# A change to a kernel

A Trainium2 kernel in raw Bass. Each change is traced through the code before it is run; then its result is given, and at the end why.

## The inputs

From the reference program:

~~~python
kernel_name = 'mk_adj_preln_d2_adj_128_b20718'
_drawn_inputs = setup_inputs
def setup_inputs(seed: int = 0):
    np.random.seed(seed)
    _w = jnp.asarray
    def _rec_inputs():
        import jax
        import jax.numpy as jnp
        _gk = jax.random.key(seed)
        x = -0.0005207 + 1.001 * jax.random.normal(jax.random.fold_in(_gk, 1), (8192, 128), jnp.float32)
        _a = jax.random.bernoulli(jax.random.fold_in(_gk, 2), 0.000488281, (8192, 8192))
        _a = jnp.logical_or(_a, jnp.swapaxes(_a, -1, -2))
        _a = jnp.logical_or(_a, jnp.eye(8192, dtype=bool))
        _af = _a.astype(jnp.float32)
        adj = _af
        return x, adj
    x, adj = _rec_inputs()
    def _L0_gnn_setup():
        import jax, jax.numpy as jnp
        import numpy as np
        N = 16384
        U = 128
        AVG_DEGREE = 32
        key = jax.random.key(seed)
        kx, ka, kw = jax.random.split(key, 3)
        x = jax.random.normal(kx, (N, U), dtype=jnp.float32)
        adj = (jax.random.uniform(ka, (N, N)) < AVG_DEGREE / N).astype(jnp.float32)
        W = jax.random.normal(kw, (U, U), dtype=jnp.float32) * 0.05
        b = jnp.zeros((U,), dtype=jnp.float32)
        return {'x': x, 'adj': adj, 'W': W, 'b': b}
    _L0_gnn_all = _L0_gnn_setup()
    _L0_gnn_in = {k: v for k, v in _L0_gnn_all.items() if k in ('W', 'b', )}
    del _L0_gnn_all
    def _L1_gnn_setup():
        import jax, jax.numpy as jnp
        import numpy as np
        N = 8192
        D_IN = 128
        D_OUT = 128
        key = jax.random.key(seed)
        k1, k2, k3, k4 = jax.random.split(key, 4)
        x = jax.random.normal(k1, (N, D_IN), dtype=jnp.float32)
        adj = jax.random.uniform(k2, (N, N), dtype=jnp.float32)
        W = jax.random.normal(k3, (D_OUT, D_IN), dtype=jnp.float32) * (1.0 / np.sqrt(D_IN))
        b = jax.random.normal(k4, (D_OUT,), dtype=jnp.float32) * 0.01
        return {'x': x, 'adj': adj, 'W': W, 'b': b}
    _L1_gnn_all = _L1_gnn_setup()
    _L1_gnn_in = {k: v for k, v in _L1_gnn_all.items() if k in ('W', 'b', )}
    del _L1_gnn_all
    return {
        "x": x,
        "adj": adj,
        "L0_gnn_W": _L0_gnn_in["W"],
        "L0_gnn_b": _L0_gnn_in["b"],
        "L1_gnn_W": _L1_gnn_in["W"],
        "L1_gnn_b": _L1_gnn_in["b"],
    }
def setup_inputs(seed=0):
    import zlib
    import numpy as np
    out = dict(_drawn_inputs(seed))
    spreads = {'L0_gnn_b': (0.0, 0.1)}
    factors = {'L1_gnn_b': 25.821}
    for name, (base, spread) in spreads.items():
        noise = np.random.default_rng([zlib.crc32(name.encode()), seed]).standard_normal(out[name].shape)
        drawn = base * np.exp(spread * noise) if base else spread * noise
        out[name] = jnp.asarray(drawn.astype(out[name].dtype))
    for name, factor in factors.items():
        out[name] = (out[name] * factor).astype(out[name].dtype)
    return out
~~~

## The kernel

This version passes the check below. Parts that the changes do not touch are left out, as marked.

~~~python
import numpy as np
import concourse.bass as bass
from concourse import mybir
from contextlib import ExitStack
F32 = mybir.dt.float32
I32 = mybir.dt.int32
ALU = mybir.AluOpType
ACT = mybir.ActivationFunctionType
AX = mybir.AxisListType
F16 = mybir.dt.float16
E4 = mybir.dt.float8e4
E5 = mybir.dt.float8e5
U8 = mybir.dt.uint8
U32 = mybir.dt.uint32
U16 = mybir.dt.uint16
P = 128
N = 8192
D = 128
NB = N // P
CW = 512
CB = CW // P
NC = N // CW
TB = 4
TC = NB // TB
RING = 4
# ... lines 26 to 28 left out
UB = 2 * TB
UC = NB // UB
WORDS = CW // 4
GB = 2
GC = UC // GB
GT = GB * UB // TB
MARK_RING = 8
TILE = TB * CW
MARK = 16.0
# ... lines 38 to 44 left out
NORM_PARTS = [16, 16, 32]
H_PART = 8
SUM_BOUND = 93000.0
# ... lines 48 to 53 stand in the diff
SIGMOID_AFTER = 8
GATE_AFTER = 10
HIGH_AFTER = 11
# ... lines 57 to 59 left out
EARLY_OUT_LAG = 2
# ... lines 61 to 63 left out
def second_pieces(n):
# ... lines 65 to 67 left out
    units = list(range(first // 2, UC))
    return [(tuple(units[a:a + 2]), a == 0 and first % 2 == 1) for a in range(0, len(units), 2)]
class Piece:
    def __init__(self, step, n, units, half):
        self.step, self.n, self.units, self.half = step, n, units, half
    def blocks(self):
        for g, u in enumerate(self.units):
            for k in range(TB if self.half and g == 0 else 0, UB):
                yield u * UB + k, g, k
PIECES = [Piece(k, n, units, half) for k, n in enumerate(SECOND_ORDER) for units, half in second_pieces(n)]
# ... lines 78 to 80 left out
def project_blocks():
    sizes = [sum(len(list(piece.blocks())) for piece in PIECES if piece.step == k) for k in range(2 * NC)]
# ... lines 83 to 91 left out
    def link(ins):
        ins.then_inc(step, 1)
        count[0] = count[0] + 1
        dve.wait_ge(step, count[0])
# ... lines 96 to 98 left out
def rsqrt(nc, link, v, r, a):
    link(nc.vector.tensor_scalar(r.bitcast(I32), v.bitcast(I32), 1, None, ALU.logical_shift_right))
    link(nc.vector.tensor_scalar(r.bitcast(I32), r.bitcast(I32), -1.0, MAGIC, ALU.mult, ALU.add))
    for _ in range(3):
        link(nc.vector.scalar_tensor_tensor(a, r, -0.5, r, ALU.mult, ALU.mult))
        link(nc.vector.tensor_tensor(a, a, v, ALU.mult))
        link(nc.vector.scalar_tensor_tensor(r, a, 1.5, r, ALU.add, ALU.mult))
def norm_scales(nc, link, stats, total, var, rstd, tmp):
    st = stats.rearrange("p (j s) -> p j s", s=6)
    tot = total.rearrange("p (j s) -> p j s", s=2)
    link(nc.vector.tensor_tensor(tot, st[:, :, 1:3], st[:, :, 4:6], ALU.add))
    link(nc.vector.tensor_tensor(tmp, st[:, :, 1], st[:, :, 4], ALU.subtract))
    link(nc.vector.scalar_tensor_tensor(tmp, tmp, 0.25, tmp, ALU.mult, ALU.mult))
    link(nc.vector.scalar_tensor_tensor(var, tot[:, :, 1], 1.0 / D, tmp, ALU.mult, ALU.add))
    link(nc.vector.tensor_scalar(var, var, EPS, None, ALU.add))
    rsqrt(nc, link, var, rstd, tmp)
class GeneralSignals:
    def __init__(self, sem):
        self.x_in = [sem(f"g_x_in{q}") for q in range(4)]
        self.tile_in = [sem(f"g_tile_in{s}") for s in range(RING)]
        self.tile_mm, self.tile_red, self.degstep = sem("g_tile_mm"), sem("g_tile_red"), sem("g_degstep")
        self.degacc_done, self.own_ready = sem("g_degacc_done"), sem("g_own_ready")
        self.nT_ready, self.z_done, self.zb_ready = sem("g_nT_ready"), sem("g_z_done"), sem("g_zb_ready")
        self.sig_ready, self.node_ready, self.gated = sem("g_sig_ready"), sem("g_node_ready"), sem("g_gated")
        self.xch_in = [sem("g_xch_in0"), sem("g_xch_in1")]
        self.xn_ready = sem("g_xn_ready")
        self.xn_out = [sem("g_xn_out0"), sem("g_xn_out1")]
        self.stat_done, self.scale_step, self.rs_done = sem("g_stat_done"), sem("g_scale_step"), sem("g_rs_done")
        self.stats_ready, self.xb_ready, self.out_ready = sem("g_stats_ready"), sem("g_xb_ready"), sem("g_out_ready")
        self.out_done = [sem("g_out_done0"), sem("g_out_done1")]
        self.neigh_done, self.ln_stat, self.ln_step = sem("g_neigh_done"), sem("g_ln_stat"), sem("g_ln_step")
        self.ln_ready, self.h_ready, self.deg_done = sem("g_ln_ready"), sem("g_h_ready"), sem("g_deg_done")
# ... lines 131 to 138 stand in the diff
            return ctx.enter_context(nc.sbuf_tensor(name, shape, dt))
        def pb(name):
# ... lines 141 to 150 stand in the diff
        bits = sb("bits", [P, NC * UC * WORDS], U32)
        marks = sb("marks", [P, MARK_RING * TILE], U8)
        unused = sb("unused", [P, TILE], U8)
        kept_marks = sb("kept_marks", [P, KEPT * CB * CW], U8)
        w_sb = sb("w_sb", [P, 2 * D])
        b_sb = sb("b_sb", [P, 2 * D])
        ident = sb("ident", [P, P])
        ident8 = sb("ident8", [P, P], E4)
        ones = sb("ones", [P, P])
        ones16 = sb("ones16", [P, 1], F16)
        count16 = sb("count16", [P, CW], F16)
        first_row = sb("first_row", [P, 1])
        stats = sb("stats", [P, NB * 6])
        mv = sb("mv", [P, NB * 2])
        var = sb("var", [P, NB])
        rstd = sb("rstd", [P, NB])
        tmp = sb("tmp", [P, NB])
        nmr = sb("nmr", [P, NB])
        deg = sb("deg", [P, NB])
        dinv = sb("dinv", [P, NB])
# ... lines 171 to 177 stand in the diff
        alpha = sb("alpha", [P, 1])
        nT = sb("nT", [P, 2 * CW])
        stage = sb("stage", [P, CW])
        zb = sb("zb", [P, CW])
        sig = sb("sig", [P, CW])
        y = sb("y", [P, CW])
        xch = sb("xch", [P, 2 * CW])
# ... lines 185 to 190 stand in the diff
        degtile = xch[:, CW:2 * CW]
        acc_ps = [pb("acc0_ps"), pb("acc1_ps")]
        early_ps = pb("early_ps")
        kept_ps = [pb(f"kept{n}_ps") for n in range(KEPT)]
        z_ps = pb("z_ps")
        misc_ps = pb("misc_ps")
        deg_ps, differ_ps, scol_ps, wsum_ps = misc_ps[:, 0:CB], misc_ps[:, CB:CB + 1], misc_ps[:, 8:9], misc_ps[:, D:2 * D]
# ... lines 198 to 203 stand in the diff
        ln_stat, ln_step, ln_ready = sem("ln_stat"), sem("ln_step"), sem("ln_ready")
        hy_ready, hhi_ready, h_ready = sem("hy_ready"), sem("hhi_ready"), sem("h_ready")
        marked, counted, tile_mm = sem("marked"), sem("counted"), sem("tile_mm")
        pack4_ready, pack2_ready, bits_ready = sem("pack4_ready"), sem("pack2_ready"), sem("bits_ready")
# ... lines 208 to 211 left out
        nT_ready, z_done, zb_ready, sig_ready = sem("nT_ready"), sem("z_done"), sem("zb_ready"), sem("sig_ready")
# ... lines 213 to 216 left out
        dinv_step, gated, xn_ready, stat_done, scale_step, rs_done, stats_ready = (
            sem("dinv_step"), sem("gated"), sem("xn_ready"), sem("stat_done"), sem("scale_step"), sem("rs_done"), sem("stats_ready"))
        xch_in, xn_out, out_done = ([sem(f"xch_in{q}") for q in range(2)], [sem(f"xn_out{q}") for q in range(2)],
                                    [sem(f"out_done{q}") for q in range(2)])
        y2_ready, hi2_ready, node2_ready = sem("y2_ready"), sem("hi2_ready"), sem("node2_ready")
        xb_ready, out_ready = sem("xb_ready"), sem("out_ready")
# ... lines 223 to 226 left out
        kept_v = kept_marks[:, :].bitcast(U32).rearrange("p (n q w) -> p n q w", n=KEPT, q=CB)
# ... lines 228 to 231 left out
        def lo_of(node, j, n=1):
            return node[:, (NB + j) * D:(NB + j + n) * D]
        def b3(ap):
            return ap.rearrange("p (j d) -> p j d", d=D)
        def bias(which):
            return b_sb[:, which * D:(which + 1) * D].unsqueeze(1).to_broadcast([P, CB, D])
        def half(buf, par):
            return buf[:, par * CW:(par + 1) * CW]
        def slot(i):
            return ring[:, (i % RING) * TILE:(i % RING + 1) * TILE]
        def mark_tile(g):
            return marks[:, (g % MARK_RING) * TILE:(g % MARK_RING + 1) * TILE]
# ... lines 244 to 249 stand in the diff
        def branch(eng, fast, general):
            eng.wait_ge(flag_ready, 1)
            found = eng.value_load(flag[0:1, 0:1], min_val=0, max_val=1)
# ... lines 253 to 264 left out
        def _(sp):
            def load_x(a, n, arrived):
                sp.dma_start(b3(node_b[:, a * D:(a + n) * D]), x_v[:, a:a + n, :]).then_inc(arrived, 16)
            def load_tile(g):
# ... lines 269 to 286 stand in the diff
            for k, n in enumerate(SECOND_ORDER):
                par = k % 2
                if k >= 2:
                    sp.wait_ge(xn_ready, k - 1)
                sp.dma_start(b3(half(xch, par)), x_v[:, n * CB:(n + 1) * CB, :]).then_inc(xch_in[par], 16)
                if n >= KEPT:
                    sp.wait_ge(part_out, 16 * (n - KEPT + 1))
                    before = [k2 for k2, n2 in enumerate(SECOND_ORDER) if n2 >= KEPT and PART_RANK[n2] == PART_RANK[n] - PART_SLOTS]
# ... lines 295 to 309 stand in the diff
                for p in range(3):
                    def body(turn, least):
                        first = least == 0
                        for par in range(2):
                            c = turn * 2 + par
                            for i in range(TC):
                                g = c * TC + i + NC * TC * p
                                if not (p == 0 and first and par == 0 and i < RING):
                                    sp.wait_ge(G.tile_mm, g - RING + 1)
                                    if p == 0 or (p == 1 and first and par == 0 and i < RING):
                                        sp.wait_ge(G.tile_red, g - RING + 1)
                                sp.dma_start(slot(i), adj_t[bass.ds(c * TC + i, 1), :, :].rearrange("o p n -> p (o n)")
                                             ).then_inc(G.tile_in[i % RING], 16)
                    chunks(sp, body)
            branch(sp, lambda: sp.wait_ge(flag_ready, 1), general)
        @block.gpsimd
        def _(pool):
            nc.gpsimd.memset(ident[:, :], 0.0).then_inc(ident_zero, 1)
            pool.wait_ge(ident_zero, 1)
            nc.gpsimd.affine_select(out=ident[:, :], in_=ident[:, :], compare_op=ALU.not_equal, fill=1.0, base=0,
                                    pattern=[[-1, P]], channel_multiplier=1).then_inc(ident_set, 1)
            for part in range(NB // H_PART):
                pool.wait_ge(hy_ready, part + 1)
                nc.gpsimd.tensor_scalar(hi_of(node_a16, part * H_PART, H_PART), blocks(node_b, part * H_PART, H_PART),
# ... lines 334 to 338 left out
            def general():
                def body(turn, least):
                    for par in range(2):
# ... lines 342 to 346 left out
                        nc.gpsimd.tensor_copy(half(own, par), blocks(node_a, c * CB, CB)).then_inc(G.own_ready, 1)
# ... lines 348 to 350 left out
        def _(pe):
            def settle():
                pe.sem_inc(settled, 1)
            def project(t, w):
                pe.wait_ge(nT_ready, t + 1)
                if t > 2 * NC:
                    pe.wait_ge(out_ready, t - 2 * NC)
# ... lines 358 to 386 left out
            pe.wait_ge(w_in, 64)
            for c in range(NC):
                kept = [(n, q) for q in range(CB) for n in range(2 if c == 2 else KEPT)] if c >= 2 else []
                kept_at = KEPT_AFTER[:len(kept)]
                done = 0
                for i in range(TC):
# ... lines 393 to 399 stand in the diff
                        j = i * TB + q
                        byte = m[:, q * CW:(q + 1) * CW].bitcast(E4)
                        nc.tensor.matmul(acc_ps[c % 2][:, :], hi_of(node_a16, j), byte, start=(j == 0), stop=False)
                        last = nc.tensor.matmul(acc_ps[c % 2][:, :], lo_of(node_a16, j), byte, start=False, stop=(j == NB - 1))
# ... lines 404 to 411 left out
                    last.then_inc(tile_mm, 1)
# ... lines 413 to 418 left out
                    if c >= 1 and i == PROJECT_AFTER:
                        project(c - 1, w_sb[:, 0:D])
                    if c >= 2 and i == PROJECT_AFTER:
                        degree_columns(c - 2)
                    while done < len(kept) and kept_at[done] == i:
                        if done == 0:
# ... lines 425 to 427 left out
                        last = kept_block(c, *kept[done])
                        done += 1
                        if done == len(kept):
                            last.then_inc(kept_used, 1)
            for m, piece in enumerate(PIECES):
                k = piece.step
                second = k < NC
                n = piece.n
# ... lines 436 to 442 stand in the diff
                if first_of_step and k >= 2:
                    pe.wait_ge(nT_ready, NC + k - 1)
                settle()
                piece_blocks = list(piece.blocks())
                if first_of_step:
                    of_step = 0
                for at, (j, g, k8) in enumerate(piece_blocks):
# ... lines 450 to 456 left out
                    byte = slot(m).bitcast(U8)[:, o:o + CW]
                    opens = first_of_step and at == 0 and not (second and n < KEPT)
# ... lines 459 to 461 left out
                    if of_step == PROJECT_BLOCK[k]:
                        project(NC + k - 1, w_sb[:, 0:D] if k <= NC else w_sb[:, D:2 * D])
# ... lines 464 to 469 left out
            project(3 * NC - 1, w_sb[:, D:2 * D])
            def general():
                def g_project(t, par, p, first):
                    pe.wait_ge(G.nT_ready, t + 1)
                    if not (first and p == 0):
                        pe.wait_ge(G.zb_ready, t)
                    w = w_sb[:, 0:D] if p < 2 else w_sb[:, D:2 * D]
# ... lines 477 to 488 left out
                for p in range(3):
                    h = node_b if p == 1 else node_a
                    def body(turn, least):
                        first = least == 0
                        for par in range(2):
                            c = turn * 2 + par
                            t = c + NC * p
                            for i in range(TC):
                                pe.wait_ge(G.tile_in[i % RING], 16 * (t * (TC // RING) + i // RING + 1))
# ... lines 498 to 501 left out
                                for q in range(TB):
                                    j = i * TB + q
                                    last = nc.tensor.matmul(acc_ps[par][:, :], h[:, j * D:(j + 1) * D], slot(i)[:, q * CW:(q + 1) * CW],
                                                            start=(j == 0), stop=(j == NB - 1 and p < 2))
                                last.then_inc(G.tile_mm, 1)
# ... lines 507 to 514 left out
                                last.then_inc(G.neigh_done, 1)
                    chunks(pe, body)
                g_project(3 * NC - 1, 1, 2, False)
# ... lines 518 to 523 stand in the diff
                for j in range(first, first + H_PART):
                    last = nc.scalar.activation(blocks(node_b, j, 1), blocks(node_b, j, 1), ACT.Relu,
                                                bias=nmr[:, j:j + 1], scale=rstd[:, j:j + 1])
                last.then_inc(hy_ready, 1)
            def sums_out(t):
                act.wait_ge(tile_mm, (t + 1) * TC)
                if t >= 2:
                    act.wait_ge(z_done, t - 1)
                nc.scalar.mul(half(nT, t % 2), acc_ps[t % 2][:, :], 1 / (ONE * H_SCALE)).then_inc(nT_ready, 1)
            def early_out(c):
                act.wait_ge(tile_mm, c * TC + c - 1)
# ... lines 535 to 544 left out
            def high_part(c):
                act.wait_ge(yn_ready, c + 1)
                nc.scalar.mul(hi_of(node_b16, c * CB, CB), y[:, :], -1 / LO).then_inc(hi_ready, 1)
# ... lines 548 to 563 stand in the diff
                        sigmoid(c - 1)
                    if c >= 1 and i == HIGH_AFTER:
                        high_part(c - 1)
                    done = (g - EARLY_OUT_LAG) // (TC + 1)
                    if KEPT <= done < NC and done * (TC + 1) + EARLY_OUT_LAG == g:
                        early_out(done)
# ... lines 570 to 573 left out
            for k, n in enumerate(SECOND_ORDER):
# ... lines 575 to 588 left out
                act.wait_ge(xn_ready, k + 1)
                act.dma_start(xn_v[:, n * CB:(n + 1) * CB, :], b3(half(xnew, par))).then_inc(xn_out[par], 16)
            def store_out(n):
                act.wait_ge(out_ready, n + 1)
                act.dma_start(out_v[:, n * CB:(n + 1) * CB, :], b3(half(xnew, n % 2))).then_inc(out_done[n % 2], 16)
            for n in range(NC):
                act.wait_ge(slot_used, FIRST_PIECE[NC + n + 1])
                act.wait_ge(z_done, 2 * NC + n - 1)
# ... lines 597 to 602 stand in the diff
                    act.wait_ge(out_done[par], 16 * NC // 2)
            def general():
                for q in range(4):
# ... lines 606 to 610 left out
                for p in range(3):
                    def body(turn, least):
                        first = least == 0
                        for par in range(2):
                            c = turn * 2 + par
                            t = c + NC * p
                            if p == 1 and not first:
                                act.wait_ge(G.xn_ready, c - 1)
                            if p == 2 and first:
                                act.wait_ge(G.xn_ready, NC - 1 + par)
                            if p == 2 and not first:
                                act.wait_ge(G.xb_ready, c - 1)
                            if p == 2 and first and par == 0:
                                act.wait_ge(G.xn_out[0], 16 * NC // 2)
                                act.wait_ge(G.xn_out[1], 16 * NC // 2)
                            if p > 0:
                                src = x_v if p == 1 else xn_v
                                act.dma_start(b3(half(xch, par)), src[:, bass.ds(c * CB, CB), :]).then_inc(G.xch_in[par], 16)
                            if p == 2:
                                act.wait_ge(G.neigh_done, c + 1)
                            else:
                                act.wait_ge(G.tile_mm, TC * (t + 1))
                            nc.scalar.copy(half(nT, par), acc_ps[par][:, :]).then_inc(G.nT_ready, 1)
# ... lines 634 to 636 left out
                            if p == 1:
# ... lines 638 to 643 left out
                                act.wait_ge(G.xn_ready, c + 1)
                                act.dma_start(xn_v[:, bass.ds(c * CB, CB), :], b3(half(xnew, par))).then_inc(G.xn_out[par], 16)
                            if p == 2:
                                act.wait_ge(G.out_ready, c + 1)
                                act.dma_start(out_v[:, bass.ds(c * CB, CB), :], b3(half(xnew, par))).then_inc(G.out_done[par], 16)
# ... lines 649 to 653 left out
        def _(dve):
            def norm(sems, arrived, part, a, n, scale):
# ... lines 656 to 661 left out
                dve.wait_ge(stat, part + 1)
                link = chain(dve, step, (SCALE_STEPS + 1) * part)
# ... lines 664 to 667 left out
            def first_norm(part):
                norm((ln_stat, ln_step, ln_ready), x_in[part], part, sum(NORM_PARTS[:part]), NORM_PARTS[part], H_SCALE)
            def h_low(part):
                dve.wait_ge(hhi_ready, part + 1)
                nc.vector.tensor_tensor(lo_of(node_a16, part * H_PART, H_PART), blocks(node_b, part * H_PART, H_PART),
                                        hi_of(node_a16, part * H_PART, H_PART), ALU.subtract).then_inc(h_ready, 1)
            def mark(g):
                dve.wait_ge(tile_in[g % RING], 16 * (g // RING + 1))
                if g >= MARK_RING:
                    dve.wait_ge(tile_mm, g - MARK_RING + 1)
                nc.vector.tensor_scalar(mark_tile(g), slot(g), 1.0, MARK, ALU.is_equal, ALU.mult).then_inc(marked, 1)
# ... lines 679 to 685 stand in the diff
                dve.wait_ge(pack4_ready, r + 1)
                p4 = pack4.rearrange("p (g h w) -> p g h w", g=GB, h=2)
                nc.vector.scalar_tensor_tensor(pack2.rearrange("p (g w) -> p g w", g=GB), p4[:, :, 0, :], 2, p4[:, :, 1, :],
# ... lines 689 to 694 left out
            def count_one(c, step):
                link = chain(dve, count_step, COUNT_STEPS * c + step)
                src = bits[:, c * UC * WORDS:(c + 1) * UC * WORDS]
                a, b, n4, n2, n1 = count_a, count_b, 4 * WORDS, 2 * WORDS, WORDS
                def fields(to, of, shift, mask):
                    if shift:
                        link(nc.vector.tensor_scalar(to, of, shift, mask, ALU.logical_shift_right, ALU.bitwise_and))
                    else:
                        link(nc.vector.tensor_scalar(to, of, mask, None, ALU.bitwise_and))
                def plus(to, of, z, op=ALU.add):
                    link(nc.vector.tensor_tensor(to.bitcast(U16), of.bitcast(U16), z.bitcast(U16), op))
# ... lines 706 to 728 left out
            def count_columns(c):
                if c > 0:
                    dve.wait_ge(dcol_done, c)
                nc.vector.tensor_scalar(count16[:, :], count_a[:, 0:WORDS].bitcast(U8), 1.0, None, ALU.mult, ALU.add,
                                        accum_out=one_count[:, c:c + 1]).then_inc(counted16, 1)
            def degrees(c):
                dve.wait_ge(dcol_done, c + 1)
                nc.vector.tensor_scalar(deg[:, c * CB:(c + 1) * CB], deg_ps, 1.0, None, ALU.add).then_inc(deg_done, 1)
# ... lines 737 to 744 left out
            def add_bias(t):
# ... lines 746 to 748 left out
                nc.vector.tensor_tensor(b3(zb[:, :]), b3(z_ps[:, :]), bias(0), ALU.add).then_inc(zb_ready, 1)
            def scale_z(c):
                dve.wait_ge(zb_ready, c + 1)
                s4 = s_row[:, :].unsqueeze(1).to_broadcast([P, CB, D])
                nc.vector.tensor_tensor(b3(y[:, :]), b3(zb[:, :]), s4, ALU.mult).then_inc(zs_ready, 1)
# ... lines 754 to 761 left out
            def feature_scales():
                link = chain(dve, bound_step, 0)
                dve.wait_ge(wsum_done, 1)
                link(nc.vector.tensor_scalar(wsq, wsum_ps, 1e-30, None, ALU.add))
                rsqrt(nc, link, wsq, bound, wtmp)
                link(nc.vector.tensor_tensor(bound, bound, wsq, ALU.mult))
                link(nc.vector.scalar_tensor_tensor(wtmp, b_sb[:, 0:D], -1.0, b_sb[:, 0:D], ALU.mult, ALU.max))
                link(nc.vector.scalar_tensor_tensor(bound, bound, SUM_BOUND, wtmp, ALU.mult, ALU.add))
                link(nc.vector.tensor_scalar(bound, bound, 1e-18, None, ALU.max))
                link(nc.vector.tensor_scalar(bound.bitcast(I32), bound.bitcast(I32), 0x7F800000, None, ALU.bitwise_and))
                nc.vector.tensor_scalar(s_row[:, :].bitcast(I32), bound.bitcast(I32), -1.0, float((127 + 127 + 14) << 23),
                                        ALU.mult, ALU.add).then_inc(s_ready, 1)
                dve.wait_ge(s_ready, 1)
            def scale_back():
# ... lines 776 to 778 left out
                nc.vector.tensor_scalar(alpha[:, :].bitcast(I32), alpha[:, :].bitcast(I32), -1.0,
                                        float((127 + 127 + ONE_LOG) << 23), ALU.mult, ALU.add).then_inc(alpha_ready, 1)
            nc.vector.memset(ones[:, :], 1.0).then_inc(ones_set, 1)
            nc.vector.memset(ones16[:, :], 1.0).then_inc(ones_set, 1)
            nc.vector.memset(first_row[:, :], 0.0).then_inc(row_zero, 1)
# ... lines 784 to 798 stand in the diff
                        pack_last(r - 1)
                    if i % GT == GT - 1:
                        pack_half(r)
                    if c == 0 and i == 9:
                        dve.wait_ge(w_in, 64)
                        nc.vector.tensor_tensor(wsq, w_sb[:, 0:D], w_sb[:, 0:D], ALU.mult).then_inc(wsq_ready, 1)
# ... lines 805 to 827 left out
            def unpack(m):
                piece = PIECES[m]
                if m >= RING:
                    dve.wait_ge(slot_used, m - RING + 1)
                to = slot(m).bitcast(U32).rearrange("p (g k w) -> p g k w", g=GB, k=UB)
                a, n = piece.units[0], len(piece.units)
                for k in range(UB):
                    skip = 1 if piece.half and k < TB else 0
# ... lines 836 to 841 left out
            def own_node(m, piece, last):
# ... lines 843 to 845 left out
                to = slot(m).bitcast(E4)
                three = to[:, first:first + 3 * (CW + P)].rearrange("p (q w) -> p q w", q=3)[:, :, 0:P]
                fourth = to[:, first + 3 * (CW + P):first + 3 * (CW + P) + P]
                nc.vector.tensor_tensor(three, three, ident8[:, :].unsqueeze(1).to_broadcast([P, 3, P]), ALU.add, saturate=False)
                nc.vector.tensor_tensor(fourth, fourth, ident8[:, :], ALU.add, saturate=False).then_inc(unpacked, 1)
            def sums_in(k):
                n, par = SECOND_ORDER[k], k % 2
                dve.wait_ge(slot_used, FIRST_PIECE[k + 1])
                if n < KEPT:
                    nc.vector.tensor_scalar(half(nT, par), kept_ps[n][:, :], alpha[:, 0:1], None, ALU.mult).then_inc(nT_ready, 1)
                else:
                    dve.wait_ge(part_in[PART_RANK[n] % PART_SLOTS], 16 * (PART_RANK[n] // PART_SLOTS + 1))
                    nc.vector.scalar_tensor_tensor(half(nT, par), acc_ps[par][:, :], alpha[:, 0:1], part_slot(n),
                                                   ALU.mult, ALU.add).then_inc(nT_ready, 1)
            def finish_second(k):
                n, par, t = SECOND_ORDER[k], k % 2, NC + k
                xn = half(xnew, par)
# ... lines 863 to 866 left out
                dve.wait_ge(xch_in[par], 16 * (k // 2 + 1))
                if k >= 2:
                    dve.wait_ge(xn_out[par], 16 * (k // 2))
                nc.vector.tensor_tensor(xn, half(xch, par), zb[:, :], ALU.add).then_inc(xn_ready, 1)
                dve.wait_ge(xn_ready, k + 1)
# ... lines 872 to 878 left out
                            var[:, 0:CB], rstd[:, 0:CB], tmp[:, 0:CB])
                nc.vector.scalar_tensor_tensor(rstd[:, 0:CB], rstd[:, 0:CB], H_SCALE, dinv[:, n * CB:(n + 1) * CB],
                                               ALU.mult, ALU.mult).then_inc(rs_done, 1)
# ... lines 882 to 887 stand in the diff
                nc.vector.tensor_tensor(b3(half(xch, par)), b3(half(xch, par)), bias(1), ALU.add).then_inc(xb_ready, 1)
            def finish_third(n):
                par = n % 2
                dve.wait_ge(z_done, 2 * NC + n + 1)
                dve.wait_ge(xb_ready, n + 1)
                if n < 2:
                    dve.wait_ge(xn_out[par], 16 * NC // 2)
# ... lines 895 to 897 left out
                for b in range(CB):
                    o = par * CW + b * D
                    last = nc.vector.scalar_tensor_tensor(xnew[:, o:o + D], z_ps[:, b * D:(b + 1) * D],
# ... lines 901 to 916 stand in the diff
            for step in range(COUNT_STEPS):
                count_one(NC - 1, step)
# ... lines 919 to 923 left out
            unpack(RING - 1)
            low_part(NC - 1)
            made = RING
            for k in range(2 * NC):
# ... lines 928 to 935 left out
                while made < min(len(PIECES), FIRST_PIECE[k + 1] + RING - 1):
                    if made == FIRST_PIECE[NC]:
                        dve.wait_ge(ident8_set, 1)
                    unpack(made)
                    made += 1
# ... lines 941 to 950 stand in the diff
            def general():
                for q in range(4):
                    norm((G.ln_stat, G.ln_step, G.ln_ready), G.x_in[q], q, q * 16, 16, 1.0)
                for p in range(3):
                    def body(turn, least):
                        first = least == 0
                        for par in range(2):
                            c = turn * 2 + par
                            t = c + NC * p
                            if p == 0:
                                acc = half(degacc, par)
                                for i in range(TC):
                                    g = c * TC + i
                                    dve.wait_ge(G.tile_in[i % RING], 16 * (c * (TC // RING) + i // RING + 1))
                                    if i == 0 and not first:
                                        dve.wait_ge(G.dcol_done, c - 1)
                                    til = slot(i).rearrange("p (q n) -> p n q", q=TB)
                                    nc.vector.tensor_reduce(acc if i == 0 else degtile, til, AX.X, ALU.add).then_inc(G.tile_red, 1)
                                    dve.wait_ge(G.tile_red, g + 1)
                                    if i > 0:
                                        last = nc.vector.tensor_tensor(acc, acc, degtile, ALU.add)
                                        last.then_inc(G.degacc_done if i == TC - 1 else G.degstep, 1)
                                        if i < TC - 1:
                                            dve.wait_ge(G.degstep, c * (TC - 2) + i)
                                dve.wait_ge(G.z_done, c + 1)
                                nc.vector.tensor_tensor(b3(zb[:, :]), b3(z_ps[:, :]), bias(0), ALU.add).then_inc(G.zb_ready, 1)
                                dve.wait_ge(G.dcol_done, c + 1)
                                nc.vector.tensor_scalar(deg[:, bass.ds(c * CB, CB)], deg_ps, 1.0, None, ALU.add).then_inc(G.deg_done, 1)
# ... lines 979 to 981 left out
                            zb3, z3, x_c, xn = b3(zb[:, :]), b3(z_ps[:, :]), half(xch, par), half(xnew, par)
                            dve.wait_ge(G.z_done, t + 1)
                            if p == 1:
                                nc.vector.tensor_tensor(zb3, z3, bias(0), ALU.add).then_inc(G.zb_ready, 1)
# ... lines 986 to 988 left out
                                dve.wait_ge(G.xch_in[par], 16 * turn + 16)
                                if not first:
                                    dve.wait_ge(G.xn_out[par], 16 * turn)
                                nc.vector.tensor_tensor(xn, x_c, zb[:, :], ALU.add).then_inc(G.xn_ready, 1)
                                dve.wait_ge(G.xn_ready, c + 1)
# ... lines 994 to 1007 left out
                            else:
                                dd = dinv[:, bass.ds(c * CB, CB)].unsqueeze(2).to_broadcast([P, CB, D])
                                nc.vector.tensor_tensor(zb3, z3, dd, ALU.mult).then_inc(G.zb_ready, 1)
                                dve.wait_ge(G.zb_ready, t + 1)
                                dve.wait_ge(G.xch_in[par], 16 * (NC // 2 + turn + 1))
                                if first:
                                    dve.wait_ge(G.xn_out[par], 16 * (NC // 2))
                                else:
                                    dve.wait_ge(G.out_done[par], 16 * turn)
                                nc.vector.tensor_tensor(b3(xn), b3(x_c), bias(1), ALU.add).then_inc(G.xb_ready, 1)
                                dve.wait_ge(G.xb_ready, c + 1)
                                nc.vector.tensor_tensor(xn, xn, zb[:, :], ALU.add).then_inc(G.out_ready, 1)
                    chunks(dve, body)
                    if p == 0:
# ... lines 1022 to 1029 left out
                        link(nc.vector.tensor_tensor(dinv[:, :], dinv[:, :], tmp[:, :], ALU.add))
            branch(dve, lambda: dve.wait_ge(flag_ready, 1), general)
def kernel(x, adj, L0_gnn_W, L0_gnn_b, L1_gnn_W, L1_gnn_b):
    import concourse.bacc as bacc
    from concourse.bass_utils import run_bass_kernel_spmd
# ... lines 1035 to 1041 stand in the diff
        "w1t": np.ascontiguousarray(np.asarray(L1_gnn_W).T),
# ... lines 1043 to 1049 stand in the diff
~~~

## The check

Each version is built for the chip and then run in the instruction-level simulator with its race detector on. The run must end, and the outputs must be finite and agree with the reference within bounds. A version can fail by a data race, a semaphore race, a deadlock, NaN or inf, wrong values, a read of memory that it has not written, or a refusal by the build. The simulator fills memory that was never written with NaN and refuses most reads of bytes that still belong to an earlier tile. The race detector takes semaphore waits and drains, with what follows from them, as order. Queue order serves between TensorE's matmuls and transposes, except in the row-tile case below; on another engine it does not order a compute instruction's write after an earlier compute instruction's read, whatever the distance. It also counts as data races, when nothing orders them, two engines on one PSUM bank and 32-partition quadrant, reads included; two matmuls from different row tiles of one tiling mode into one bank and quadrant; and two Pool instructions in which different Q7 cores both read or both write the same 16 partitions, the cores being counted from each operand's start partition. A wait on an engine's compute instruction covers its earlier compute instructions. Most reads of SBUF or PSUM bytes last written under another tensor's name are refused, padding included.

## Change 1, to the kernel above

~~~diff
--- before.py
+++ after.py
@@ -48,6 +48,17 @@
 KEPT = 3
 KEPT_AFTER = (4, 5, 5, 6, 7, 7, 8, 9, 9, 10, 11, 11)
 COUNT_STEPS = 11
+ACT_MARKED = [0, 1, 2, 3, 4, 5, 7, 9, 11, 13] + [TC + i for i in range(1, TC, 2)] + [g for g in range(2 * TC, 5 * TC) if g % 4 == 3]
+LATE = list(range(TC)) + ACT_MARKED[10:]
+LATE_STEP = 3
+H_BEFORE = {1: (0, 1), 4: (2,), 5: (3,), 6: (4,), 8: (5,), 10: (6,), 12: (7,)}
+def marked_upto(g):
+    return sum(h not in ACT_MARKED for h in range(g + 1))
+def act_marked_upto(g):
+    return sum(h in ACT_MARKED for h in range(g + 1))
+def signed_upto(g):
+    return sum(h not in LATE for h in range(g + 1))
+SIGNED = signed_upto(NC * TC - 1)
 SUMS_OUT_AFTER = 2
 PROJECT_AFTER = 4
 BIAS_AFTER = 7
@@ -131,8 +142,8 @@
         self.dcol_done, self.dinv_step = sem("g_dcol_done"), sem("g_dinv_step")
 def program(nc, x, adj, w0, b0, w1t, b1, out):
     adj_t = adj.rearrange("(t p) n -> t p n", p=P)
-    x_v = x.rearrange("(j p) d -> p j d", p=P)
-    out_v = out.rearrange("(j p) d -> p j d", p=P)
+    x_v = x.rearrange("p (j d) -> p j d", d=D)
+    out_v = out.rearrange("p (j d) -> p j d", d=D)
     ctx = ExitStack()
     with ctx:
         def sb(name, shape, dt=F32):
@@ -141,10 +152,10 @@
             return ctx.enter_context(nc.psum_tensor(name, [P, CW], F32))
         def sem(name):
             return ctx.enter_context(nc.semaphore(name))
-        xn_dram = nc.dram_tensor("xn_scratch", [N, D], F32, kind="Internal").ap()
+        xn_dram = nc.dram_tensor("xn_scratch", [P, NB * D], F32, kind="Internal").ap()
         part_dram = nc.dram_tensor("part_scratch", [(NC - KEPT) * P, CW], F32, kind="Internal").ap()
         part_v = part_dram.rearrange("(c p) n -> c p n", p=P)
-        xn_v = xn_dram.rearrange("(j p) d -> p j d", p=P)
+        xn_v = xn_dram.rearrange("p (j d) -> p j d", d=D)
         node_a = sb("node_a", [P, NB * D])
         node_b = sb("node_b", [P, NB * D])
         ring = sb("ring", [P, RING * TILE])
@@ -171,7 +182,8 @@
         nz_count = sb("nz_count", [P, NC * TC])
         nz_chunk = sb("nz_chunk", [P, NC])
         one_count = sb("one_count", [P, NC])
-        differ = sb("differ", [P, NC])
+        differ = sb("differ", [P, NC + len(LATE)])
+        late_one = sb("late_one", [P, len(LATE)])
         flag_f = sb("flag_f", [P, 1])
         flag = sb("flag", [P, 1], I32)
         s_row = sb("s_row", [P, D])
@@ -185,6 +197,7 @@
         xnew = sb("xnew", [P, 2 * CW])
         count_a, count_b = sb("count_a", [P, 2 * CW], U32), sb("count_b", [P, 2 * CW], U32)
         pack4, pack2 = xnew[:, :].bitcast(U32), xch[:, 0:CW].bitcast(U32)
+        late_junk = count_a[:, 0:TILE // 4].bitcast(U8)
         wsq, bound, wtmp = stage[:, 0:D], stage[:, D:2 * D], stage[:, 2 * D:3 * D]
         parts_in = marks[:, :].bitcast(F32)
         degacc, own = parts_in[:, 0:2 * CW], parts_in[:, 2 * CW:4 * CW]
@@ -198,6 +211,7 @@
         G = GeneralSignals(sem)
         x_in = [sem(f"x_in{u}") for u in range(len(NORM_PARTS))]
         w_in = sem("w_in")
+        act_marked, late_in, late_counted, late_ones = sem("act_marked"), [sem("late_in0"), sem("late_in1")], sem("late_counted"), sem("late_ones")
         tile_in = [sem(f"tile_in{s}") for s in range(RING)]
         ones_set, ident_zero, ident_set, ident8_set, row_zero = (
             sem("ones_set"), sem("ident_zero"), sem("ident_set"), sem("ident8_set"), sem("row_zero"))
@@ -244,6 +258,8 @@
         def part_slot(n):
             q = PART_RANK[n] % PART_SLOTS
             return parts_in[:, q * CW:(q + 1) * CW]
+        def late_slot(e):
+            return parts_in[:, (e % 2) * TILE:(e % 2 + 1) * TILE]
         def unpack_bit(dst, src, k):
             shift = ALU.logical_shift_left if BIT[k] < MARK_BIT else ALU.logical_shift_right
             return nc.vector.tensor_scalar(dst, src, abs(MARK_BIT - BIT[k]), MARK_WORD, shift, ALU.bitwise_and)
@@ -269,18 +285,19 @@
                 sp.dma_start(slot(g), adj_t[g, :, :]).then_inc(tile_in[g % RING], 16)
             load_x(0, NORM_PARTS[0], x_in[0])
             load_tile(0)
-            sp.dma_start(w_sb[:, 0:D], w0).then_inc(w_in, 16)
-            sp.dma_start(w_sb[:, D:2 * D], w1t).then_inc(w_in, 16)
-            sp.dma_start(b_sb[:, 0:D], b0.to_broadcast([P, D])).then_inc(w_in, 16)
-            sp.dma_start(b_sb[:, D:2 * D], b1.to_broadcast([P, D])).then_inc(w_in, 16)
             load_x(NORM_PARTS[0], NORM_PARTS[1], x_in[1])
             load_tile(1)
+            load_x(NORM_PARTS[0] + NORM_PARTS[1], NORM_PARTS[2], x_in[2])
             load_tile(2)
-            load_x(NORM_PARTS[0] + NORM_PARTS[1], NORM_PARTS[2], x_in[2])
             load_tile(3)
             for g in range(RING, NC * TC):
-                sp.wait_ge(marked, g - RING + 1)
-                sp.wait_ge(counted, g - RING + 1)
+                had = g - RING
+                if had in ACT_MARKED:
+                    sp.wait_ge(act_marked, act_marked_upto(had))
+                else:
+                    sp.wait_ge(marked, marked_upto(had))
+                if had not in LATE:
+                    sp.wait_ge(counted, signed_upto(had))
                 load_tile(g)
             sp.wait_ge(tile_mm, NC * TC)
             sp.wait_ge(bits_ready, NC * GC)
@@ -295,15 +312,22 @@
                     if before:
                         sp.wait_ge(nT_ready, NC + before[0] + 1)
                     sp.dma_start(part_slot(n), part_v[n - KEPT, :, :]).then_inc(part_in[PART_RANK[n] % PART_SLOTS], 16)
-            for n in range(NC):
-                par = n % 2
-                if n < 2:
-                    sp.wait_ge(xn_ready, NC - 1 + n)
-                    sp.wait_ge(xn_out[0], 16 * NC // 2)
-                    sp.wait_ge(xn_out[1], 16 * NC // 2)
-                else:
-                    sp.wait_ge(out_ready, n - 1)
-                sp.dma_start(b3(half(xch, par)), xn_v[:, n * CB:(n + 1) * CB, :]).then_inc(xch_in[par], 16)
+            def load_node(n):
+                sp.dma_start(b3(half(xch, n % 2)), xn_v[:, n * CB:(n + 1) * CB, :]).then_inc(xch_in[n % 2], 16)
+            for n in range(2):
+                sp.wait_ge(xn_ready, NC - 1 + n)
+                sp.wait_ge(xn_out[0], 16 * NC // 2)
+                sp.wait_ge(xn_out[1], 16 * NC // 2)
+                load_node(n)
+            sp.wait_ge(nT_ready, 2 * NC)
+            for n in range(NC - 2):
+                for e in range(n * LATE_STEP, min((n + 1) * LATE_STEP, len(LATE))):
+                    if e >= 2:
+                        sp.wait_ge(late_counted, e - 1)
+                        sp.wait_ge(late_ones, e - 1)
+                    sp.dma_start(late_slot(e), adj_t[LATE[e], :, :]).then_inc(late_in[e % 2], 16)
+                sp.wait_ge(out_ready, n + 1)
+                load_node(n + 2)
             def general():
                 for q in range(4):
                     load_x(q * 16, 16, G.x_in[q])
@@ -393,7 +417,10 @@
                     g = c * TC + i
                     if c == 0 and i % 2 == 0:
                         pe.wait_ge(h_ready, i // 2 + 1)
-                    pe.wait_ge(marked, g + 1)
+                    if g in ACT_MARKED:
+                        pe.wait_ge(act_marked, act_marked_upto(g))
+                    else:
+                        pe.wait_ge(marked, marked_upto(g))
                     settle()
                     m = mark_tile(g)
                     for q in range(TB):
@@ -436,7 +463,7 @@
                 first_of_step, last_of_step = m == FIRST_PIECE[k], m + 1 == FIRST_PIECE[k + 1]
                 into = kept_ps[n] if second and n < KEPT else acc_ps[k % 2]
                 node, low = (node_b16, E5) if second else (node_a16, E4)
-                if k == NC + 6 and first_of_step:
+                if k == NC + 14 and first_of_step:
                     pe.wait_ge(differ_ready, 1)
                     nc.tensor.matmul(differ_ps, ones[:, :], flag_f[:, :], start=True, stop=True).then_inc(differ_sum, 1)
                 pe.wait_ge(unpacked, m + 1)
@@ -518,6 +545,16 @@
             branch(pe, lambda: pe.wait_ge(flag_ready, 1), general)
         @block.scalar
         def _(act):
+            act.dma_start(w_sb[:, 0:D], w0).then_inc(w_in, 16)
+            act.dma_start(w_sb[:, D:2 * D], w1t).then_inc(w_in, 16)
+            act.dma_start(b_sb[:, 0:D], b0.to_broadcast([P, D])).then_inc(w_in, 16)
+            act.dma_start(b_sb[:, D:2 * D], b1.to_broadcast([P, D])).then_inc(w_in, 16)
+            def act_mark(g):
+                act.wait_ge(tile_in[g % RING], 16 * (g // RING + 1))
+                if g >= MARK_RING:
+                    act.wait_ge(tile_mm, g - MARK_RING + 1)
+                    act.wait_ge(pack4_ready, (g - MARK_RING) // GT + 1)
+                nc.scalar.mul(mark_tile(g), slot(g), MARK).then_inc(act_marked, 1)
             def make_h(part):
                 first = part * H_PART
                 act.wait_ge(ln_ready, 1 + [sum(NORM_PARTS[:q + 1]) > first for q in range(len(NORM_PARTS))].index(True))
@@ -548,16 +585,16 @@
             for c in range(NC):
                 for i in range(TC):
                     g = c * TC + i
-                    if c == 0 and i == 2:
-                        make_h(0)
-                        make_h(1)
-                    if c == 0 and i % 2 == 0 and 4 <= i < NB // H_PART * 2:
-                        make_h(i // 2)
-                    act.wait_ge(tile_in[g % RING], 16 * (g // RING + 1))
-                    if g > 0:
-                        act.wait_ge(counted, g)
-                    nc.scalar.activation(unused[:, :], slot(g).bitcast(U32), ACT.Sign,
-                                         accum_out=nz_count[:, g:g + 1]).then_inc(counted, 1)
+                    if g in ACT_MARKED:
+                        act_mark(g)
+                    for part in H_BEFORE.get(g + 1, ()):
+                        make_h(part)
+                    if g not in LATE:
+                        act.wait_ge(tile_in[g % RING], 16 * (g // RING + 1))
+                        if signed_upto(g) > 1:
+                            act.wait_ge(counted, signed_upto(g) - 1)
+                        nc.scalar.activation(unused[:, :], slot(g).bitcast(U32), ACT.Sign,
+                                             accum_out=nz_count[:, g:g + 1]).then_inc(counted, 1)
                     if c >= 1 and i == SUMS_OUT_AFTER:
                         sums_out(c - 1)
                     if c >= 1 and i == SIGMOID_AFTER:
@@ -597,6 +634,13 @@
                 nc.scalar.mul(half(nT, n % 2), acc_ps[n % 2][:, :], 1 / (ONE * H_SCALE)).then_inc(nT_ready, 1)
                 if n > 0:
                     store_out(n - 1)
+                for e in range(n * LATE_STEP, min((n + 1) * LATE_STEP, len(LATE))):
+                    act.wait_ge(late_in[e % 2], 16 * (e // 2 + 1))
+                    act.wait_ge(counted, SIGNED)
+                    if e > 0:
+                        act.wait_ge(late_counted, e)
+                    nc.scalar.activation(unused[:, :], late_slot(e).bitcast(U32), ACT.Sign,
+                                         accum_out=nz_count[:, LATE[e]:LATE[e] + 1]).then_inc(late_counted, 1)
             store_out(NC - 1)
             def fast():
                 for par in range(2):
@@ -679,7 +723,8 @@
             def pack_half(r):
                 first = (r * GT % MARK_RING) * TILE
                 m = marks[:, first:first + GT * TILE].bitcast(U32).rearrange("p (g h w) -> p g h w", g=GB, h=2)
-                dve.wait_ge(marked, (r + 1) * GT)
+                dve.wait_ge(marked, marked_upto((r + 1) * GT - 1))
+                dve.wait_ge(act_marked, act_marked_upto((r + 1) * GT - 1))
                 nc.vector.scalar_tensor_tensor(pack4.rearrange("p (g w) -> p g w", g=GB), m[:, :, 0, :], 1, m[:, :, 1, :],
                                                ALU.logical_shift_left, ALU.bitwise_or).then_inc(pack4_ready, 1)
             def pack_again(r):
@@ -784,15 +829,17 @@
             dve.wait_ge(row_zero, 1)
             nc.vector.memset(first_row[0:1, :], 1.0).then_inc(ones_set, 1)
             first_norm(0)
+            first_norm(1)
             for c in range(NC):
                 for i in range(TC):
                     g = c * TC + i
                     r = g // GT
-                    mark(g)
+                    if g not in ACT_MARKED:
+                        mark(g)
                     if c == 0 and i % 2 == 0:
                         h_low(i // 2)
-                    if c == 0 and i in (1, 3):
-                        first_norm(i // 2 + 1)
+                    if c == 0 and i == 2:
+                        first_norm(2)
                     if i % GT == 0 and g > 0:
                         pack_again(r - 1)
                     if i % GT == 1 and g > 1:
@@ -882,6 +929,13 @@
                 dve.wait_ge(rs_done, k + 1)
                 twice_mean = mv[:, 0:2 * CB].rearrange("p (j s) -> p j s", s=2)[:, :, 0]
                 nc.vector.scalar_tensor_tensor(nmr[:, 0:CB], twice_mean, -0.5, rstd[:, 0:CB], ALU.mult, ALU.mult).then_inc(stats_ready, 1)
+            def late_check(n):
+                for e in range(n * LATE_STEP, min((n + 1) * LATE_STEP, len(LATE))):
+                    dve.wait_ge(late_in[e % 2], 16 * (e // 2 + 1))
+                    if e > 0:
+                        dve.wait_ge(late_ones, e)
+                    nc.vector.tensor_scalar(late_junk, late_slot(e), 1.0, None, ALU.is_equal, ALU.add,
+                                            accum_out=late_one[:, e:e + 1]).then_inc(late_ones, 1)
             def prepare_out(n):
                 par = n % 2
                 dve.wait_ge(xch_in[par], 16 * (NC // 2 + n // 2 + 1))
@@ -901,16 +955,23 @@
                                                           dinv[:, n * CB + b:n * CB + b + 1], xch[:, o:o + D], ALU.mult, ALU.add)
                 last.then_inc(out_ready, 1)
             def compare_counts():
-                dve.wait_ge(counted, NC * TC)
+                dve.wait_ge(late_counted, len(LATE))
+                dve.wait_ge(late_ones, len(LATE))
                 link = chain(dve, flag_step, 0)
                 link(nc.vector.tensor_reduce(nz_chunk[:, :], nz_count[:, :].rearrange("p (c i) -> p c i", i=TC), AX.X, ALU.add))
                 dve.wait_ge(counted16, NC)
-                link(nc.vector.tensor_tensor(differ[:, :], nz_chunk[:, :], one_count[:, :], ALU.not_equal))
+                link(nc.vector.tensor_tensor(differ[:, 0:NC], nz_chunk[:, :], one_count[:, :], ALU.not_equal))
+                done = 0
+                for of in (nz_count[:, 0:TC], nz_count[:, TC:2 * TC].rearrange("p (i s) -> p i s", s=2)[:, :, 1],
+                           nz_count[:, 2 * TC:5 * TC].rearrange("p (i s) -> p i s", s=4)[:, :, 3]):
+                    n = of.shape[1]
+                    link(nc.vector.tensor_tensor(differ[:, NC + done:NC + done + n], of, late_one[:, done:done + n], ALU.not_equal))
+                    done += n
                 nc.vector.tensor_reduce(flag_f[:, :], differ[:, :], AX.X, ALU.max).then_inc(differ_ready, 1)
             last = NC * GC - 1
             pack_again(last)
             pack_last(last)
-            dve.wait_ge(counted, NC * TC)
+            dve.wait_ge(counted, SIGNED)
             dve.wait_ge(bits_ready, NC * GC)
             for m in range(RING - 1):
                 unpack(m)
@@ -941,10 +1002,11 @@
                 if k < NC:
                     sums_in(k)
                 else:
+                    late_check(k - NC)
                     prepare_out(k - NC)
-                if k == NC + 3:
+                if k == NC + 13:
                     compare_counts()
-                if k == NC + 8:
+                if k == NC + 15:
                     dve.wait_ge(differ_sum, 1)
                     nc.vector.tensor_scalar(flag[:, :], differ_ps, 0.0, None, ALU.is_gt).then_inc(flag_ready, 1)
             finish_third(NC - 1)
@@ -1035,7 +1097,7 @@
     nc = bacc.Bacc("TRN2", target_bir_lowering=False, num_devices=1, dynamic_dma_scratch_size=1024)
     tiles = np.asarray(adj).reshape(NC, CW, TC, TB, P).transpose(0, 2, 4, 3, 1)
     arrays = {
-        "x": np.ascontiguousarray(x),
+        "x": np.ascontiguousarray(np.asarray(x).reshape(NB, P, D).transpose(1, 0, 2)).reshape(P, NB * D),
         "adj": np.ascontiguousarray(tiles).reshape(NC * TC * P, TB * CW),
         "w0": np.ascontiguousarray(L0_gnn_W),
         "b0": np.ascontiguousarray(L0_gnn_b).reshape(1, D),
@@ -1043,7 +1105,7 @@
         "b1": np.ascontiguousarray(L1_gnn_b).reshape(1, D),
     }
     args = [nc.dram_tensor(k, a.shape, mybir.dt.from_np(a.dtype), kind="ExternalInput").ap() for k, a in arrays.items()]
-    out = nc.dram_tensor("out", (N, D), F32, kind="ExternalOutput").ap()
+    out = nc.dram_tensor("out", (P, NB * D), F32, kind="ExternalOutput").ap()
     program(nc, *args, out)
     r = run_bass_kernel_spmd(nc, [arrays], core_ids=[0])
-    return r.results[0]["out"]
+    return np.ascontiguousarray(np.asarray(r.results[0]["out"]).reshape(P, NB, D).transpose(1, 0, 2)).reshape(N, D)
~~~

### Trace

1. Hunks in order.
 - Constants: ACT_MARKED, LATE, LATE_STEP, H_BEFORE, the count helpers, SIGNED.
 - x_v, out_v, xn_v and xn_scratch become partition-major, [P, NB*D].
 - `differ` widens; `late_one` is new; `late_junk` aliases count_a; semaphores act_marked, late_in[2], late_counted, late_ones; `late_slot` aliases marks.
 - SP: weight loads leave, x parts reorder, ring reload waits change, late tiles are loaded in the third pass.
 - PE: mark waits split; the differ matmul moves from step NC+6 to NC+14.
 - ACT: weight loads, act_mark, the make_h schedule, Sign only for tiles outside LATE, late Sign in the third pass.
 - DVE: pack_half waits, first_norm order, mark skipped for ACT tiles, late_check, compare_counts, flag steps.
 - Host: x and out are permuted.

2. Constants. TC = 16, UB = 8, UC = 8, GB = 2, GC = 4, GT = 4. ACT_MARKED holds 10 tiles in chunk 0 (0-5, 7, 9, 11, 13), 8 odd ones 17..31, and 12 of 32..79 with g % 4 = 3. LATE = 16 + 8 + 12 = 36, so SIGNED = 220. LATE_STEP 3 gives n = 0..11 exactly 36 entries, and SP's `range(NC - 2)` = 0..13 covers them. Every ACT-marked tile is in LATE. `differ` has 16 + 36 = 52 columns; the three slices have 16, 8 and 12. Their order equals LATE's (0..15; 17, 19, ..; 35, 39, ..). All 52 are written before the reduce.

3. Layout. Host x is reshape(NB, P, D).transpose(1, 0, 2), so x_v[p, j] is row j*128+p, as before. Output undoes it. xn_scratch is written and read through the same xn_v. Consistent.

4. Ring reload: can a DMA overwrite a tile still to be read? For had = 0, LATE and ACT-marked, the only reader is act_mark(0), covered by `act_marked` 1. For had = 6 the reader is DVE, marked_upto(6) = 1. For had = 16, DVE marks (marked_upto(16) = 7) and ACT signs (signed_upto = 1); both are waited. Tile 17 is read by ACT only. Tile 255 has both readers. Each counter has one incrementing engine, so each threshold names one instruction. DVE's unpack over the ring waits `counted` SIGNED, and the last four tiles are not ACT-marked. No race.

5. Marks ring. act_mark(9) overwrites slot 1: it waits tile_mm 2 (PE has read tile 1) and pack4_ready 1 (group 0 packed). act_mark(31): tile_mm 24, pack4_ready 23//4+1 = 6, group 5 being tiles 20-23. DVE's own mark(4r) follows pack_again(r-2)'s wait on pack4_ready. pack_half(0) waits marked 0 and act_marked 4, covering tiles 0-3; pack_half(1) waits marked 1 and act_marked 7. PE waits the counter of the engine that made its tile. Value: 1.0 * 16 stored as byte 16, the same as DVE's.

6. Can the start deadlock? ACT: mark 0, make_h(0), make_h(1), marks 1-3, make_h(2), mark 4, make_h(3), mark 5, make_h(4). make_h(2) and (3) need ln_ready 2, from first_norm(1) ahead of DVE's loop. make_h(4) needs first_norm(2), run at DVE i = 2 after h_low(1), which needs only make_h(1). h_low(4) at i = 8 needs make_h(4) at ACT g = 5; h_low(7) at i = 14 needs make_h(7) at g = 11, after act_mark(11), whose needs are tile_mm 4 (h_ready 2) and pack4_ready 1. act_mark(13) needs tile_mm 6 (h_ready 3) and pack_half(1) at DVE i = 7. In general act_mark(g) needs a pack issued by DVE no later than index g-5, which waits for ACT marks below g. No cycle.

7. Middle chunks. At g = 18 ACT's sums_out(0) waits tile_mm 16; tile 15 depends on earlier marks only. At g = 43 ACT marks before high_part, so DVE's pack at i = 11 is not held by it; high_part needs DVE's gate, set at 10. Closes as far as printed lines show; the bodies of the gate and sigmoid are left out.

8. Weights. Four ACT DMAs each add 16 to w_in; PE and DVE wait 64. Whole total, so order among them is irrelevant. ACT can issue DMAs through hardware descriptors, as the Trainium skill's DMA page says.

9. Late slots over marks. 2 x 2048 floats = 4096 floats = 16384 bytes, exactly marks. Who could still read them? PE tile reads end under `tile_mm` NC*TC, packs under `bits_ready`, part slots under `sp.wait_ge(nT_ready, 2 * NC)`. Could an ACT increment of third-pass n = 0 fill that 32 early? SP has already waited xn_ready NC at load_node(1), and xn_ready 16 follows the projection of sums 31, whose PE wait is nT_ready 32. All sums_in reads are finished.

10. Late semaphores. Load e waits late_counted and late_ones e-1, meaning reader e-2 has finished on both engines. late_in[e % 2] reaches 16*(e//2+1) with one DMA in flight per semaphore, heeding the skill's warning on shared DMA semaphores. ACT's `unused` rewrite waits counted 220 and late_counted e; DVE's late_junk rewrite waits late_ones e.

11. late_junk is 512 words = 2048 bytes of count_a's 4096. The last DVE read there is count_columns(15), which increments counted16; degrees waits dcol_done, which follows PE's use of it. Whether that lands before late_check(0) is in lines left out, but the degree scale dinv needed by pass two requires it. The accumulating tensor_scalar has the same two-op form as count_columns, into an fp32 column, with the byte output holding 0 or 1.

12. Third-pass deadlock? DVE late_check(n) needs loads 3n..3n+2; load 3n+2 needs late_counted 3n+1, hence ACT iteration n. That needs slot_used FIRST_PIECE[NC+n+1], whose pieces the while loop unpacks before late_check, and store_out(n-1), needing out_ready n. SP reaches iteration n only after out_ready n too. finish_third(n-1) supplies it; its call in the loop is left out, but the lines from `if k < NC` to `finish_third(NC - 1)` show no call after late_check, so it stands earlier. PE step NC+n needs out_ready n-1 and nT_ready 32+n, from earlier ACT and DVE iterations. At n = 11 the last three loads behave alike. No cycle.

13. Flag. compare_counts at k = 29 waits late_counted 36 (ACT n = 11) and its own late_ones 36. PE waits differ_ready at the start of step 30; DVE's needs of PE in iteration 29 stop within step 29. DVE's differ_sum wait comes at 31. Sign of bits 0x3F800000 is 1, so the nonzero and one counts agree and the flag is 0. The general branch is not taken.

14. Space: node_a, node_b, ring 98304; bits 65536; marks 16384; unused 2048; kept 6144: 188416. Through dinv 196288 (small columns padded to 32 bytes); counts, differ, late_one, flags, s_row, alpha 198432; nT through y 210720; xch and xnew 218912; count_a and count_b 227104. Against 229376 less a 1024-byte scratch, about 223 KiB, it fits by about 1 KiB.

15. Weighing: no fault stands. The riskiest new access is the late DMA into marks, closed by `sp.wait_ge(nT_ready, 2 * NC)` and the late_counted/late_ones waits. The remaining doubt is the left-out loop order on DVE and the tight space. The forecast is a pass.

Verdict before the run: it passes the check (chance of passing: 82 in 100).

### Result

The version passed the check. It also gave the right result on a Trainium2 chip.

## Why change 1 passed

A near version failed with a data race:

~~~text
RaceCondition: Single-core race (core 0)
WRITE(count_a) without proper synchronization with prior op WRITE(count_a) which is DVE instruction #1658, but this WRITE is only synchronized with DVE instructions through #1639.
Prior Instruction I-16075 : DVE TensorScalarPtr wait:S[late_in0]>=16 out=[dt.uint8@count_a_set:[[4096, 128], [1, 2048]], dt.float32@late_one_set:[[36, 128], [1, 1]]] in=[dt.float32@marks_set:[[4096, 128], [1, 2048]], 1] op0=AluOpType.is_equal reverse0=False op1=AluOpType.add reverse1=False apply_transpose=False is_tensor_scalar_addr=False is_scalar_tensor_tensor=False is_tensor_tensor_scan=False negate_second_output=False  update:S[late_ones]++1
[cut]
~~~

From that version to this one:

~~~diff
--- before.py
+++ after.py
@@ -933,4 +933,6 @@
                 for e in range(n * LATE_STEP, min((n + 1) * LATE_STEP, len(LATE))):
                     dve.wait_ge(late_in[e % 2], 16 * (e // 2 + 1))
+                    if e > 0:
+                        dve.wait_ge(late_ones, e)
                     nc.vector.tensor_scalar(late_junk, late_slot(e), 1.0, None, ALU.is_equal, ALU.add,
                                             accum_out=late_one[:, e:e + 1]).then_inc(late_ones, 1)
~~~

The easiest break is the scratch output of `late_check`. All 36 trips write the same 2048 bytes, `late_junk`, in `count_a`; nothing reads them, only `late_one` is used. Trip e is held by `late_in[e % 2]`, which tells of a load, and the loads of e = 0 and 1 wait on no late reader. From e = 2 the load waits `late_ones` e-1, which covers readers only up to e-2. So `late_in` does not order every trip e behind trip e-1. `dve.wait_ge(late_ones, e)` does, since every trip increments `late_ones`.

The near version differs only in lacking that wait. The prior write in its message waits `S[late_in0]>=16`, writes uint8 `[1, 2048]` of `count_a` and increments `late_ones`: the form of trip 0. The second write is cut from the print, likely trip 1; it was ordered with DVE only through #1639, not #1658.

The rule is the check's and the message's: DVE queue order does not order two writes of the same bytes. The Trainium skill calls the VectorE queue strict FIFO with a drain after each op, yet measured that this drain does not make a same-engine read-after-write safe; it measures no write-after-write. Harm on a chip from the near version is not run, and unlikely, as the bytes are unread.

The trace in hindsight. The forecast was right. Step 10 decided it: "DVE's late_junk rewrite waits late_ones e" is the line whose absence the near version's run shows as a race. Recounted: 36 late tiles, SIGNED 220, 52 `differ` columns, 227104 bytes against about 223 KiB. The message's `[[4096, 128], [1, 2048]]` agrees with step 11's sizes.

Steps 7, 11 and 12 leaned on left-out lines: step 7 on the gate and sigmoid bodies, step 11 on the order of `count_columns` readers before `late_check`, step 12 on where `finish_third` is called in the loop. Step 14 counted only printed buffers. The pass settles those doubts for the simulator, the space among them; the separate chip run gave the right result.

To carry over. When a loop added on VectorE writes every trip to one scratch buffer, even one that nothing reads, look for a wait that covers the previous trip, or an explicit drain: a wait on the input's DMA does not order the two writes unless the load was itself issued behind a wait that covers the previous trip.
